# A change to a kernel

A Trainium2 kernel in Tile for eight cores. Each change is traced through the code before it is run; then its result is given, and at the end why.

## The inputs

From the reference program:

~~~python
kernel_name = 'mk_seq_postln_d1_jaxref_r4_87d275'
~~~

The reference program's inputs, by name, type and shape, before any split over the cores:

~~~text
L0_attn_u: bfloat16 [2, 2048, 512]
L0_attn_W_in: bfloat16 [2184, 512]
L0_attn_conv_w: bfloat16 [1152, 4]
L0_attn_conv_b: bfloat16 [1152]
L0_attn_dt_bias: bfloat16 [8]
L0_attn_A_log: bfloat16 [8]
L0_attn_D: bfloat16 [8]
L0_attn_norm_w: bfloat16 [1024]
L0_attn_W_out: bfloat16 [512, 1024]
L0_ffn_W_up: bfloat16 [2048, 512]
L0_ffn_W_gate: bfloat16 [2048, 512]
L0_ffn_W_down: bfloat16 [512, 2048]
~~~

## The kernel

This version passes the check below. Lines that stand in the diff are not repeated here, as marked.

~~~python
import numpy as np
import ml_dtypes
import concourse.bass as bass
import concourse.tile as tile
from concourse import mybir
from concourse.kernels.custom_comms.mesh import tile_mesh_allgather_device
BF = mybir.dt.bfloat16
F32 = mybir.dt.float32
ACT = mybir.ActivationFunctionType
ALU = mybir.AluOpType
GROUPS = [list(range(8))]
ALL8 = ("core_a", "core_b", "hbm")
def input_shard_spec():
    return {
        "L0_attn_u": ("core_a", None, None),
        "L0_attn_W_out": (None, ALL8),
        "L0_attn_norm_w": (ALL8,),
        "L0_ffn_W_up": (ALL8, None),
        "L0_ffn_W_gate": (ALL8, None),
        "L0_ffn_W_down": (None, ALL8),
    }
def _tables():
    i = np.arange(128)
    ident = np.eye(128)
    tri_gt = (i[:, None] > i[None, :]) * 1.0
    tri_le = (i[:, None] <= i[None, :]) * 1.0
    ones = np.ones((128, 128))
    dup_b = ((i[:, None] < 64) & (i[:, None] == i[None, :] % 64)) * 1.0
    dup_c = ((i[:, None] >= 64) & (i[:, None] - 64 == i[None, :] % 64)) * 1.0
    cst = np.concatenate([ident, tri_gt, tri_le, ones, dup_b, dup_c], axis=1)
# ... lines 31 to 42 stand in the diff
    win = ins["L0_attn_W_in"]
# ... lines 44 to 55 stand in the diff
        cp = es.enter_context(tc.tile_pool(name="cp", bufs=1))
        wk = es.enter_context(tc.tile_pool(name="wk", bufs=2))
        pp = es.enter_context(tc.tile_pool(name="pp", bufs=6, space=bass.MemoryType.PSUM))
        ps = es.enter_context(tc.tile_pool(name="ps", bufs=2, space=bass.MemoryType.PSUM))
        def big(shape=(128, 512), dt=F32, name="pbig"):
            return pp.tile(list(shape), dt, tag="big", name=name)
        def small(shape, dt=F32, name="psml"):
            return ps.tile(list(shape), dt, tag="sml", name=name)
        def ct(shape, dt, name, tag=None):
# ... lines 65 to 96 stand in the diff
            for w in range(2):
                nc.gpsimd.dma_start(
                    out=cb_bc[half * 64:half * 64 + 64, w:w + 1],
                    in_=cbv[1024 + w * 64:1088 + w * 64][:, None],
# ... lines 101 to 162 stand in the diff
        mxd = ct([128, 4, 8], F32, "mxd")
        nc.vector.tensor_scalar(mxd[:], xdt[:], 0.0, None, op0=ALU.max)
# ... lines 165 to 183 stand in the diff
        nc.vector.tensor_copy(dec[64:128, :, :], ewp[64:128, 1, :, :, 1])
        pd = ct([128, 5, 4], F32, "pd")
# ... lines 186 to 265 stand in the diff
                for i in range(4):
                    for k in range(4):
                        nc.tensor.matmul(
                            pm[:, i * 128:(i + 1) * 128],
                            xT[:, hf * 4 + i, 1 + k + c * 128:129 + k + c * 128],
                            dg[:, hf * 4 + i, k, :],
                            start=False, stop=(k == 3 and i == 3),
                        )
# ... lines 274 to 286 stand in the diff
                nc.tensor.matmul(pS[o:o + 64, h // 2, :], Bw[:, c, h, :], xtok[:, c, h * 128:(h + 1) * 128], start=True, stop=True)
            dst = Tt[:, 0:512].rearrange("p (g q) -> p g q", g=4) if c == 3 else Pl[:, c + 1, :, :]
            if c == 0:
                nc.vector.tensor_copy(dst, pS[:])
# ... lines 291 to 354 stand in the diff
            nc.vector.bn_aggr(mv[:], st[:])
            rs = wk.tile([128, 1], F32, name="rs", tag="rs")
# ... lines 357 to 398 stand in the diff
~~~

## The check

Each version is built for the chip and then run in the instruction-level simulator with its race detector on. The run must end, and the outputs must be finite and agree with the reference within bounds. A version can fail by a data race, a semaphore race, a deadlock, NaN or inf, wrong values, a read of memory that it has not written, or a refusal by the build. The simulator fills memory that was never written with NaN and refuses most reads of bytes that still belong to an earlier tile. Tile gives a tile its slot at its first write; tiles of one tag take their slots in the order in which the code first writes them, while other ready work may be reordered; a deadlock over slots is found when the kernel is built.

## Change 1, to the kernel above

~~~diff
--- before.py
+++ after.py
@@ -31,12 +31,16 @@
     per = np.zeros((8, 128, 32), np.float32)
     for r in range(8):
         per[r, :, 0] = 1.0 if r % 4 else 0.0
-        for j in range(8):
-            m = 1.0 if (j // 4 == r // 4 and j < r) else 0.0
-            per[r, :, 1 + j] = m
-            per[r, :, 9 + j] = 1.0 - m
+        for j in range(3):
+            m = 1.0 if j < r % 4 else 0.0
+            per[r, :, 4 + 4 * j:8 + 4 * j] = m
+            per[r, :, 16 + 4 * j:20 + 4 * j] = 1.0 - m
     return cst.astype(ml_dtypes.bfloat16), per
+NWARM = 9
 def kernel(tc, ins, outs):
+    with tc.manual_schedule():
+        _kernel(tc, ins, outs)
+def _kernel(tc, ins, outs):
     nc = tc.nc
     out = outs[0]
     u_d = ins["L0_attn_u"]
@@ -44,12 +48,6 @@
     cst_np, per_np = _tables()
     cst_d = nc.inline_tensor(cst_np, name="cst_tab")
     per_d = nc.inline_tensor(per_np, name="per_tab")
-    pid_sp = nc.sync.partition_id()
-    q_sp = nc.sync.snap((pid_sp & 3) * 512)
-    h_sp = nc.sync.snap(((pid_sp + 3) & 3) * 512 + 496)
-    pid_g = nc.gpsimd.partition_id()
-    pid_a = nc.scalar.partition_id()
-    q_a = nc.scalar.snap((pid_a & 3) * 512)
     u2 = u_d.rearrange("b l d -> (b l) d")
     from contextlib import ExitStack
     with ExitStack() as es:
@@ -65,32 +63,41 @@
             return cp.tile(list(shape), dt, name=name, tag=tag or name)
         uT = ct([128, 4, 512], BF, "uT")
         uTh = ct([128, 4, 16], BF, "uTh")
-        wTd = ct([128, 4, 16], BF, "wTd")
-        wTb = ct([128, 4, 128], BF, "wTb")
+        wTb = ct([128, 4, 144], BF, "wTb")
         wTx = ct([128, 4, 1024], BF, "wTx", "t_wTx")
         wTz = ct([128, 4, 1024], BF, "wTz", "t_wTz")
-        nc.sync.dma_start_transpose(uT[:], u2[bass.ds(q_sp, 512), :])
-        nc.sync.dma_start_transpose(wTd[:], win[2168:2184, :])
-        nc.sync.dma_start_transpose(wTb[:], win[2048:2176, :])
-        nc.sync.dma_start_transpose(uTh[:], u2[bass.ds(h_sp, 16), :])
+        pid_a = nc.scalar.partition_id()
+        q_a = nc.scalar.snap((pid_a & 3) * 512)
+        h_a = nc.scalar.snap(((pid_a + 3) & 3) * 512 + 496)
+        nc.sync.dma_start_transpose(wTb[:], win[2040:2184, :])
+        nc.scalar.dma_start_transpose(uT[:], u2[bass.ds(q_a, 512), :])
         for q in range(4):
             nc.sync.dma_start_transpose(wTx[:, :, q * 256:(q + 1) * 256], win[1024 + q * 256:1280 + q * 256, :])
+        nc.scalar.dma_start_transpose(uTh[:], u2[bass.ds(h_a, 16), :])
         for q in range(4):
             nc.sync.dma_start_transpose(wTz[:, :, q * 256:(q + 1) * 256], win[q * 256:256 + q * 256, :])
         cst = ct([128, 6, 128], BF, "cst")
-        nc.scalar.dma_start(out=cst[:], in_=cst_d[:, :].rearrange("p (a b) -> p a b", a=6))
+        nc.gpsimd.dma_start(out=cst[:], in_=cst_d[:, :].rearrange("p (a b) -> p a b", a=6))
         ident, tri_gt, tri_le, ones = cst[:, 0, :], cst[:, 1, :], cst[:, 2, :], cst[:, 3, :]
         dup_b, dup_c = cst[:, 4, :], cst[:, 5, :]
+        cw = ct([128, 9, 4], BF, "cw")
+        nc.gpsimd.dma_start(out=cw[:], in_=ins["L0_attn_conv_w"].rearrange("(a p) k -> p a k", p=128))
         rows = ct([128, 24], BF, "rows")
         nc.gpsimd.dma_start(out=rows[:, 0:8], in_=ins["L0_attn_dt_bias"][None, :].to_broadcast([128, 8]))
         nc.gpsimd.dma_start(out=rows[:, 8:16], in_=ins["L0_attn_A_log"][None, :].to_broadcast([128, 8]))
         nc.gpsimd.dma_start(out=rows[:, 16:24], in_=ins["L0_attn_D"][None, :].to_broadcast([128, 8]))
+        pid_g = nc.gpsimd.partition_id()
         per = ct([128, 32], F32, "per")
         nc.gpsimd.dma_start(out=per[:], in_=per_d[bass.ds(pid_g, 1), :, :].rearrange("o p f -> (o p) f"))
-        cw = ct([128, 9, 4], BF, "cw")
-        nc.scalar.dma_start(out=cw[:], in_=ins["L0_attn_conv_w"].rearrange("(a p) k -> p a k", p=128))
+        wun = ct([128, 2, 512], BF, "wun")
+        wgn = ct([128, 2, 512], BF, "wgn")
+        wdn = ct([128, 4, 256], BF, "wdn")
+        won = ct([128, 4, 128], BF, "won")
+        nc.scalar.dma_start(out=wun[:], in_=ins["L0_ffn_W_up"].rearrange("(a p) d -> p a d", p=128))
+        nc.scalar.dma_start(out=wgn[:], in_=ins["L0_ffn_W_gate"].rearrange("(a p) d -> p a d", p=128))
+        nc.scalar.dma_start(out=wdn[:], in_=ins["L0_ffn_W_down"].rearrange("(a p) d -> p a d", p=128))
         cb_row = ct([1, 1152], BF, "cb_row")
-        nc.scalar.dma_start(out=cb_row[:], in_=ins["L0_attn_conv_b"][None, :])
+        nc.gpsimd.dma_start(out=cb_row[:], in_=ins["L0_attn_conv_b"][None, :])
         cb_bc = ct([128, 2], BF, "cb_bc")
         cbv = ins["L0_attn_conv_b"]
         for half in range(2):
@@ -101,62 +108,53 @@
                 )
         nw = ct([128, 1], BF, "nw")
         nc.gpsimd.dma_start(out=nw[:], in_=ins["L0_attn_norm_w"][:, None])
-        wun = ct([128, 2, 512], BF, "wun")
-        wgn = ct([128, 2, 512], BF, "wgn")
-        wdn = ct([128, 4, 256], BF, "wdn")
-        won = ct([128, 4, 128], BF, "won")
-        nc.scalar.dma_start(out=wun[:], in_=ins["L0_ffn_W_up"].rearrange("(a p) d -> p a d", p=128))
-        nc.scalar.dma_start(out=wgn[:], in_=ins["L0_ffn_W_gate"].rearrange("(a p) d -> p a d", p=128))
-        nc.scalar.dma_start(out=wdn[:], in_=ins["L0_ffn_W_down"].rearrange("(a p) d -> p a d", p=128))
-        nc.scalar.dma_start(out=won[:], in_=ins["L0_attn_W_out"].rearrange("(a p) d -> p a d", p=128))
+        nc.gpsimd.dma_start(out=won[:], in_=ins["L0_attn_W_out"].rearrange("(a p) d -> p a d", p=128))
         un = ct([128, 4, 512], BF, "un")
-        nc.scalar.dma_start(out=un[:], in_=u2[bass.ds(q_a, 512), :].rearrange("(a p) d -> p a d", p=128))
+        wrm = ct([128, 512], BF, "wrm", "Gm")
+        nc.vector.memset(wrm[:], 0.0)
+        onesf = ct([128, 128], F32, "onesf")
+        nc.vector.memset(onesf[:], 1.0)
+        pwm = big(name="pwm")
+        for _ in range(NWARM):
+            nc.tensor.matmul(pwm[:], wrm[:, 0:128], wrm[:], start=True, stop=True)
+        pid_v = nc.vector.partition_id()
+        b_v = nc.vector.snap(pid_v & 4)
+        cwf = ct([128, 9, 4], F32, "cwf")
+        nc.vector.tensor_copy(cwf[:], cw[:])
+        tgf = ct([128, 128], F32, "tgf")
+        nc.vector.tensor_copy(tgf[:], tri_gt)
         rf = ct([128, 24], F32, "rf")
         nc.vector.tensor_copy(rf[:], rows[:])
         negA = ct([128, 8], F32, "negA")
         nc.scalar.activation(negA[:], rf[:, 8:16], ACT.Exp)
-        nc.vector.tensor_scalar(negA[:], negA[:], -1.0, None, op0=ALU.mult)
-        cwf = ct([128, 9, 4], F32, "cwf")
-        nc.vector.tensor_copy(cwf[:], cw[:])
-        cbf = ct([128, 2], F32, "cbf")
-        nc.vector.tensor_copy(cbf[:], cb_bc[:])
-        nwf = ct([128, 1], F32, "nwf")
-        nc.vector.tensor_copy(nwf[:], nw[:])
-        asum = ct([128, 3], F32, "asum")
-        junk = wk.tile([128, 1024], BF, name="junk", tag="junk")
-        for i, t in enumerate((wun, wgn, wdn)):
-            nc.scalar.activation(junk[:], t[:].rearrange("p a b -> p (a b)"), ACT.Abs, accum_out=asum[:, i:i + 1])
-        onesf = ct([128, 128], F32, "onesf")
-        nc.vector.memset(onesf[:], 1.0)
-        ps_s = small([1, 3], name="ps_s")
-        nc.tensor.matmul(ps_s[:], onesf[:, 0:1], asum[:], start=True, stop=True)
-        srow = ct([1, 8], F32, "srow")
-        nc.vector.memset(srow[:], 0.0)
-        nc.vector.tensor_copy(srow[:, 0:3], ps_s[:])
-        wug = ct([128, 2, 4, 256], BF, "wug")
-        wds = ct([128, 2, 512], BF, "wds")
-        wos = ct([128, 512], BF, "wos")
-        for w, t in enumerate((wun, wgn)):
-            pt = big([128, 4, 256], BF, "pt")
-            for k in range(4):
-                for a in range(2):
-                    nc.tensor.transpose(pt[:, k, a * 128:(a + 1) * 128], t[:, a, k * 128:(k + 1) * 128], ident)
-            nc.vector.tensor_copy(wug[:, w, :, :], pt[:])
-        pt = big([128, 2, 512], BF, "pt")
-        for a in range(2):
-            for k in range(4):
-                nc.tensor.transpose(pt[:, a, k * 128:(k + 1) * 128], wdn[:, k, a * 128:(a + 1) * 128], ident)
-        nc.vector.tensor_copy(wds[:], pt[:])
-        pt = big([128, 512], BF, "pt")
+        dg = ct([128, 8, 4, 128], BF, "dg")
+        dgb = ct([128, 4, 128], BF, "dgb")
+        dgc = ct([128, 4, 128], BF, "dgc")
         for k in range(4):
-            nc.tensor.transpose(pt[:, k * 128:(k + 1) * 128], won[:, k, :], ident)
-        nc.vector.tensor_scalar(wos[:], pt[:], nwf[:], None, op0=ALU.mult)
+            nc.vector.tensor_scalar(dgb[:, k, :], dup_b, cwf[:, 8, k:k + 1], None, op0=ALU.mult)
+            nc.vector.tensor_scalar(dgc[:, k, :], dup_c, cwf[:, 8, k:k + 1], None, op0=ALU.mult)
+        def pool_dg(i):
+            for k in range(4):
+                nc.gpsimd.tensor_scalar(dg[:, i, k, :], ident, cwf[:, i, k:k + 1], 1.0, op0=ALU.mult, op1=ALU.mult)
+        for i in range(5):
+            pool_dg(i)
         mhalf = ct([128, 4], F32, "mhalf")
         nc.gpsimd.memset(mhalf[:], -0.5)
+        xT = ct([128, 9, 516], BF, "xT", "t_xT")
         ps_dt = small([128, 4, 8], name="ps_dt")
         for c in range(4):
             for k in range(4):
-                nc.tensor.matmul(ps_dt[:, c, :], uT[:, k, c * 128:(c + 1) * 128], wTd[:, k, 8:16], start=k == 0, stop=k == 3)
+                nc.tensor.matmul(ps_dt[:, c, :], uT[:, k, c * 128:(c + 1) * 128], wTb[:, k, 136:144], start=k == 0, stop=k == 3)
+        ps_h = small([128, 9, 4], name="ps_h")
+        def inproj(i):
+            w, o = (wTb, 8) if i == 8 else (wTx, i * 128)
+            pm = big(name="pm")
+            for k in range(4):
+                nc.tensor.matmul(pm[:], w[:, k, o:o + 128], uT[:, k, :], start=k == 0, stop=k == 3)
+            for k in range(4):
+                nc.tensor.matmul(ps_h[:, i, :], w[:, k, o:o + 128], uTh[:, k, 12:16], start=k == 0, stop=k == 3)
+            return pm
+        pm8 = inproj(8)
         xdt = ct([128, 4, 8], F32, "xdt")
         nc.vector.tensor_tensor(xdt[:], ps_dt[:], rf[:, None, 0:8].to_broadcast([128, 4, 8]), ALU.add)
         axdt = ct([128, 4, 8], F32, "axdt")
@@ -165,19 +163,86 @@
         nc.vector.scalar_tensor_tensor(axdt[:], xdt[:], 0.0, mxd[:], op0=ALU.min, op1=ALU.subtract)
         nc.scalar.activation(axdt[:], axdt[:], ACT.Exp)
         nc.scalar.activation(axdt[:], axdt[:], ACT.Ln, bias=1.0)
+        nc.vector.tensor_copy(xT[:, 8, 4:516], pm8[:])
+        nc.vector.tensor_scalar(xT[:, 8, 0:4], ps_h[:, 8, :], per[:, 0:1], None, op0=ALU.mult)
+        pms = [inproj(0), inproj(1)]
         dt = ct([128, 4, 8], F32, "dt")
         nc.vector.tensor_tensor(dt[:], mxd[:], axdt[:], ALU.add)
         dA = ct([128, 4, 8], F32, "dA")
-        nc.vector.tensor_tensor(dA[:], dt[:], negA[:, None, :].to_broadcast([128, 4, 8]), ALU.mult)
-        tgf = ct([128, 128], F32, "tgf")
-        nc.vector.tensor_copy(tgf[:], tri_gt)
+        nc.vector.scalar_tensor_tensor(dA[:], dt[:], -1.0, negA[:, None, :].to_broadcast([128, 4, 8]), op0=ALU.mult, op1=ALU.mult)
+        rts = []
+        def build_rt(c):
+            rt = wk.tile([128, 8, 128], BF, name="rt", tag="rt")
+            for h in range(8):
+                nc.vector.tensor_scalar(rt[:, h, :], tri_le, dA[:, c, h:h + 1], None, op0=ALU.mult)
+            return rt
+        rt = build_rt(0)
         ps_w = small([128, 2, 32], name="ps_w")
         nc.tensor.matmul(ps_w[:, 0, :], tgf[:], dA[:].rearrange("p c h -> p (c h)"), start=True, stop=True)
         nc.tensor.matmul(ps_w[:, 1, :], onesf[:], dA[:].rearrange("p c h -> p (c h)"), start=True, stop=True)
         ew = ct([128, 2, 4, 8], F32, "ew")
         nc.scalar.activation(ew[:].rearrange("p a c h -> p (a c h)"), ps_w[:].rearrange("p a c -> p (a c)"), ACT.Exp)
+        for i in (0, 1):
+            nc.scalar.copy(xT[:, i, 4:516], pms[i][:])
+        asum = ct([128, 3], F32, "asum")
+        junk = wk.tile([128, 1024], BF, name="junk", tag="junk")
+        L = ct([128, 4, 8, 128], BF, "L", "t_L")
+        ec = ct([128, 4, 4, 128], BF, "ec")
+        for c in range(4):
+            pls = []
+            for g in range(2):
+                pl = big([128, 4, 128], name="pl")
+                nc.tensor.matmul(pl[:], tri_gt, rt[:, g * 4:(g + 1) * 4, :], start=True, stop=True)
+                pls.append(pl)
+            rtp = rt[:].rearrange("p (g e) s -> p g e s", e=2)
+            pe = big([128, 4, 128], name="pe")
+            nc.tensor.matmul(pe[0:64], ones[:, 0:64], rtp[:, :, 0, :], start=True, stop=True)
+            nc.tensor.matmul(pe[64:128], ones[:, 0:64], rtp[:, :, 1, :], start=True, stop=True)
+            if c < 3:
+                rt = build_rt(c + 1)
+                for i in (2 + 2 * c, 3 + 2 * c):
+                    pm = inproj(i)
+                    nc.vector.tensor_copy(xT[:, i, 4:516], pm[:])
+            for g in range(2):
+                nc.scalar.activation(L[:, c, g * 4:(g + 1) * 4, :], pls[g][:], ACT.Exp)
+            nc.scalar.activation(ec[:, c, :, :], pe[:], ACT.Exp)
+            if c < 3:
+                t = (wun, wgn, wdn)[c]
+                nc.scalar.activation(junk[:], t[:].rearrange("p a b -> p (a b)"), ACT.Abs, accum_out=asum[:, c:c + 1])
+        nc.vector.tensor_scalar(xT[:, 0:8, 0:4], ps_h[:, 0:8, :], per[:, 0:1], None, op0=ALU.mult)
         wv = ct([128, 4, 8], F32, "wv")
         nc.vector.tensor_tensor(wv[:], ew[:, 0, :, :], dt[:], ALU.mult)
+        gate = ct([128, 16], F32, "gate")
+        nc.vector.tensor_copy(gate[:, 0:4], wTx[:, 0, 0:1024:256])
+        nc.vector.tensor_copy(gate[:, 4:8], wTz[:, 0, 0:1024:256])
+        nc.vector.tensor_copy(gate[:, 8:9], uTh[:, 0, 0:1])
+        nc.vector.tensor_copy(gate[:, 9:10], uT[:, 0, 0:1])
+        nc.vector.tensor_copy(gate[:, 10:11], wTb[:, 0, 0:1])
+        sall = ct([8, 8], F32, "sall")
+        nc.vector.tensor_copy(sall[:], gate[0:8, 3:11])
+        srow = ct([1, 8], F32, "srow")
+        nc.vector.tensor_copy(srow[:], gate[0:1, 3:11])
+        ps_s = small([1, 3], name="ps_s")
+        nc.tensor.matmul(ps_s[:], onesf[:, 0:1], asum[:], start=True, stop=True)
+        nc.vector.tensor_copy(srow[:, 0:3], ps_s[:])
+        tile_mesh_allgather_device(tc, sall[:], srow[:], "R p f -> S (R p) f", replica_groups=GROUPS)
+        nc.scalar.dma_start(out=un[:], in_=u2[bass.ds(q_a, 512), :].rearrange("(a p) d -> p a d", p=128))
+        cbf = ct([128, 2], F32, "cbf")
+        nc.vector.tensor_copy(cbf[:], cb_bc[:])
+        BT = ct([128, 512], BF, "BT")
+        CT = ct([128, 512], BF, "CT")
+        for w, (dd, o) in enumerate(((dgb, BT), (dgc, CT))):
+            pm = big(name="pm")
+            for k in range(4):
+                nc.tensor.matmul(pm[:], dd[:, k, :], xT[:, 8, 1 + k:513 + k], start=k == 0, stop=k == 3)
+            nc.scalar.activation(o[:], pm[:], ACT.Silu, bias=cbf[:, w:w + 1])
+        Btok = ct([128, 4, 64], BF, "Btok")
+        pm = big([128, 4, 64], name="pm")
+        for c in range(4):
+            nc.tensor.matmul(pm[:, c, :], ones[0:1, :], cb_row[:, 1024:1088], start=True, stop=False)
+            for k in range(4):
+                nc.tensor.matmul(pm[:, c, :], xT[:, 8, 1 + k + c * 128:129 + k + c * 128], dgb[:, k, 0:64], start=False, stop=k == 3)
+        nc.scalar.activation(Btok[:], pm[:], ACT.Silu)
         dec = ct([128, 4, 4], F32, "dec")
         ewp = ew[:].rearrange("p a c (g e) -> p a c g e", e=2)
         nc.vector.tensor_copy(dec[0:64, :, :], ewp[0:64, 1, :, :, 0])
@@ -186,80 +251,17 @@
         nc.vector.memset(pd[:, 0, :], 1.0)
         for c in range(4):
             nc.vector.tensor_tensor(pd[:, c + 1, :], pd[:, c, :], dec[:, c, :], ALU.mult)
-        L = ct([128, 4, 8, 128], BF, "L")
-        ec = ct([128, 4, 4, 128], BF, "ec")
-        for c in range(4):
-            rt = wk.tile([128, 8, 128], BF, name="rt", tag="rt")
-            for h in range(8):
-                nc.vector.tensor_scalar(rt[:, h, :], tri_le, dA[:, c, h:h + 1], None, op0=ALU.mult)
-            for g in range(2):
-                pl = big([128, 4, 128], name="pl")
-                nc.tensor.matmul(pl[:], tri_gt, rt[:, g * 4:(g + 1) * 4, :], start=True, stop=True)
-                nc.scalar.activation(L[:, c, g * 4:(g + 1) * 4, :], pl[:], ACT.Exp)
-            rtp = rt[:].rearrange("p (g e) s -> p g e s", e=2)
-            pe = big([128, 4, 128], name="pe")
-            nc.tensor.matmul(pe[0:64], ones[:, 0:64], rtp[:, :, 0, :], start=True, stop=True)
-            nc.tensor.matmul(pe[64:128], ones[:, 0:64], rtp[:, :, 1, :], start=True, stop=True)
-            nc.scalar.activation(ec[:, c, :, :], pe[:], ACT.Exp)
-        sall = ct([8, 8], F32, "sall")
-        tile_mesh_allgather_device(tc, sall[:], srow[:], "R p f -> S (R p) f", replica_groups=GROUPS)
-        ps_sc = small([128, 3], name="ps_sc")
-        nc.tensor.matmul(ps_sc[:], onesf[0:8, :], sall[:, 0:3], start=True, stop=True)
-        sc = ct([128, 3], F32, "sc")
-        nc.vector.tensor_scalar(sc[:], ps_sc[:], 1.0 / (2048 * 512), 1e-8, op0=ALU.mult, op1=ALU.add)
-        isc = ct([128, 3], F32, "isc")
-        nc.vector.reciprocal(isc[:], sc[:])
-        sgd = ct([128, 1], F32, "sgd")
-        nc.vector.tensor_tensor(sgd[:], sc[:, 1:2], sc[:, 2:3], ALU.mult)
-        for i, v in enumerate((wug[:, 0, :, :].rearrange("p a b -> p (a b)"), wug[:, 1, :, :].rearrange("p a b -> p (a b)"), wds[:].rearrange("p a b -> p (a b)"))):
-            nc.vector.tensor_scalar(v, v, isc[:, i:i + 1], 192.0, op0=ALU.mult, op1=ALU.add)
-            nc.vector.tensor_scalar(v, v, 192.0, 1.0, op0=ALU.subtract, op1=ALU.min)
-            nc.vector.tensor_scalar(v, v, -1.0, None, op0=ALU.max)
-        wo_all = ct([128, 8, 512], BF, "wo_all")
-        tile_mesh_allgather_device(tc, wo_all[:], wos[:], "R p f -> S p R f", replica_groups=GROUPS)
-        wug_all = ct([128, 8, 2, 4, 256], BF, "wug_all", "big32")
-        tile_mesh_allgather_device(
-            tc, wug_all[:].rearrange("p r a b c -> p r (a b c)"), wug[:].rearrange("p a b c -> p (a b c)"), "R p f -> S p R f", replica_groups=GROUPS)
-        xT = ct([128, 9, 516], BF, "xT", "t_xT")
-        ps_h = small([128, 9, 4], name="ps_h")
-        for i in range(9):
-            w = wTb if i == 8 else wTx
-            o = 0 if i == 8 else i * 128
-            pm = big(name="pm")
-            for k in range(4):
-                nc.tensor.matmul(pm[:], w[:, k, o:o + 128], uT[:, k, :], start=k == 0, stop=k == 3)
-            for k in range(4):
-                nc.tensor.matmul(ps_h[:, i, :], w[:, k, o:o + 128], uTh[:, k, 12:16], start=k == 0, stop=k == 3)
-            if i % 2:
-                nc.scalar.copy(xT[:, i, 4:516], pm[:])
-            else:
-                nc.vector.tensor_copy(xT[:, i, 4:516], pm[:])
-        nc.vector.tensor_scalar(xT[:, :, 0:4], ps_h[:], per[:, 0:1], None, op0=ALU.mult)
-        dg = ct([128, 8, 4, 128], BF, "dg")
-        for i in range(8):
-            for k in range(4):
-                nc.gpsimd.tensor_scalar(dg[:, i, k, :], ident, cwf[:, i, k:k + 1], None, op0=ALU.mult)
-        dgb = ct([128, 4, 128], BF, "dgb")
-        dgc = ct([128, 4, 128], BF, "dgc")
-        for k in range(4):
-            nc.gpsimd.tensor_scalar(dgb[:, k, :], dup_b, cwf[:, 8, k:k + 1], None, op0=ALU.mult)
-            nc.gpsimd.tensor_scalar(dgc[:, k, :], dup_c, cwf[:, 8, k:k + 1], None, op0=ALU.mult)
-        BT = ct([128, 512], BF, "BT")
-        CT = ct([128, 512], BF, "CT")
-        for w, (dd, o) in enumerate(((dgb, BT), (dgc, CT))):
-            pm = big(name="pm")
-            for k in range(4):
-                nc.tensor.matmul(pm[:], dd[:, k, :], xT[:, 8, 1 + k:513 + k], start=k == 0, stop=k == 3)
-            nc.scalar.activation(o[:], pm[:], ACT.Silu, bias=cbf[:, w:w + 1])
-        Btok = ct([128, 4, 64], BF, "Btok")
-        pm = big([128, 4, 64], name="pm")
-        for c in range(4):
-            nc.tensor.matmul(pm[:, c, :], ones[0:1, :], cb_row[:, 1024:1088], start=True, stop=False)
-            for k in range(4):
-                nc.tensor.matmul(pm[:, c, :], xT[:, 8, 1 + k + c * 128:129 + k + c * 128], dgb[:, k, 0:64], start=False, stop=k == 3)
-        nc.scalar.activation(Btok[:], pm[:], ACT.Silu)
-        xtok = ct([128, 4, 1024], BF, "xtok")
-        for c in range(4):
+        Bw = ct([128, 4, 8, 64], BF, "Bw")
+        for c in range(4):
+            nc.vector.tensor_tensor(
+                Bw[:, c, :, :],
+                Btok[:, c, None, :].to_broadcast([128, 8, 64]),
+                wv[:, c, :, None].to_broadcast([128, 8, 64]),
+                ALU.mult)
+        for i in range(5, 8):
+            pool_dg(i)
+        xtok = ct([128, 4, 1024], BF, "xtok", "t_xtok")
+        def conv_x(c):
             for hf in range(2):
                 pm = big(name="pm")
                 nc.tensor.matmul(pm[:], ones[0:1, :], cb_row[:, hf * 512:(hf + 1) * 512], start=True, stop=False)
@@ -274,13 +276,8 @@
                 nc.scalar.activation(xtok[:, c, hf * 512:(hf + 1) * 512], pm[:], ACT.Silu)
         Pl = ct([128, 4, 4, 128], BF, "Pl")
         Tt = ct([128, 516], BF, "Tt")
-        Bw = ct([128, 4, 8, 64], BF, "Bw")
-        for c in range(4):
-            nc.vector.tensor_tensor(
-                Bw[:, c, :, :],
-                Btok[:, c, None, :].to_broadcast([128, 8, 64]),
-                wv[:, c, :, None].to_broadcast([128, 8, 64]),
-                ALU.mult)
+        nc.vector.tensor_copy(Tt[:, 512:516], pd[:, 4, :])
+        def state(c):
             pS = big([128, 4, 128], name="pS")
             for h in range(8):
                 o = (h % 2) * 64
@@ -291,64 +288,133 @@
             else:
                 for g in range(4):
                     nc.vector.scalar_tensor_tensor(dst[:, g, :], Pl[:, c, g, :], dec[:, c, g:g + 1], pS[:, g, :], op0=ALU.mult, op1=ALU.add)
-        nc.vector.tensor_copy(Tt[:, 512:516], pd[:, 4, :])
-        Tall = ct([128, 8, 516], BF, "Tall")
+        def make_M(c):
+            for h in range(8):
+                nc.vector.scalar_tensor_tensor(L[:, c, h, :], L[:, c, h, :], dt[:, c, h:h + 1], Gm[:, c, :], op0=ALU.mult, op1=ALU.mult)
+            nc.vector.tensor_tensor(ec[:, c, :, :], ec[:, c, :, :], CT[:, None, c * 128:(c + 1) * 128].to_broadcast([128, 4, 128]), ALU.mult)
+        conv_x(0)
+        pG = big([128, 4, 128], name="pG")
+        for c in range(4):
+            nc.tensor.matmul(pG[:, c, :], BT[0:64, c * 128:(c + 1) * 128], CT[0:64, c * 128:(c + 1) * 128], start=True, stop=True)
+        Gm = ct([128, 4, 128], BF, "Gm")
+        nc.vector.tensor_tensor(Gm[:], pG[:], tri_le[:, None, :].to_broadcast([128, 4, 128]), ALU.mult)
+        make_M(0)
+        wug = ct([128, 2, 4, 256], BF, "wug")
+        wds = ct([128, 2, 512], BF, "wds")
+        wos = ct([128, 512], BF, "wos")
+        ps_sc = small([128, 3], name="ps_sc")
+        nc.tensor.matmul(ps_sc[:], onesf[0:8, :], sall[:, 0:3], start=True, stop=True)
+        sc = ct([128, 3], F32, "sc")
+        nc.vector.tensor_scalar(sc[:], ps_sc[:], 1.0 / (2048 * 512), 1e-8, op0=ALU.mult, op1=ALU.add)
+        isc = ct([128, 3], F32, "isc")
+        nc.vector.reciprocal(isc[:], sc[:])
+        sgd = ct([128, 1], F32, "sgd")
+        nc.vector.tensor_tensor(sgd[:], sc[:, 1:2], sc[:, 2:3], ALU.mult)
+        c192 = ct([128, 1], F32, "c192")
+        nc.vector.memset(c192[:], 192.0)
+        nwf = ct([128, 1], F32, "nwf")
+        nc.vector.tensor_copy(nwf[:], nw[:])
+        pt = big([128, 512], BF, "pt")
+        for k in range(4):
+            nc.tensor.transpose(pt[:, k * 128:(k + 1) * 128], won[:, k, :], ident)
+        nc.vector.tensor_scalar(wos[:], pt[:], nwf[:], None, op0=ALU.mult)
+        wo_all = ct([128, 8, 512], BF, "wo_all")
+        tile_mesh_allgather_device(tc, wo_all[:], wos[:], "R p f -> S p R f", replica_groups=GROUPS)
+        def tern(v):
+            nc.vector.tensor_scalar(v, v, 193.0, 191.0, op0=ALU.min, op1=ALU.max)
+            nc.vector.tensor_scalar(v, v, 192.0, None, op0=ALU.subtract)
+        conv_x(1)
+        for w, t in enumerate((wun, wgn)):
+            pt = big([128, 4, 256], BF, "pt")
+            for k in range(4):
+                for a in range(2):
+                    nc.tensor.transpose(pt[:, k, a * 128:(a + 1) * 128], t[:, a, k * 128:(k + 1) * 128], ident)
+            nc.scalar.activation(wug[:, w, :, :], pt[:], ACT.Identity, bias=c192[:], scale=isc[:, w:w + 1])
+        for w in range(2):
+            tern(wug[:, w, :, :].rearrange("p a b -> p (a b)"))
+        wug_all = ct([128, 8, 2, 4, 256], BF, "wug_all")
+        tile_mesh_allgather_device(
+            tc, wug_all[:].rearrange("p r a b c -> p r (a b c)"), wug[:].rearrange("p a b c -> p (a b c)"), "R p f -> S p R f", replica_groups=GROUPS)
+        state(0)
+        conv_x(2)
+        state(1)
+        pt = big([128, 2, 512], BF, "pt")
+        for a in range(2):
+            for k in range(4):
+                nc.tensor.transpose(pt[:, a, k * 128:(k + 1) * 128], wdn[:, k, a * 128:(a + 1) * 128], ident)
+        nc.scalar.activation(wds[:], pt[:], ACT.Identity, bias=c192[:], scale=isc[:, 2:3])
+        make_M(1)
+        conv_x(3)
+        state(2)
+        tern(wds[:].rearrange("p a b -> p (a b)"))
+        zs = ct([128, 8, 512], BF, "zs", "t_zs")
+        def zproj(i):
+            pm = big(name="pm")
+            for k in range(4):
+                nc.tensor.matmul(pm[:], wTz[:, k, i * 128:(i + 1) * 128], uT[:, k, :], start=k == 0, stop=k == 3)
+            nc.scalar.activation(zs[:, i, :], pm[:], ACT.Silu)
+        zproj(0)
+        state(3)
+        Tall = ct([128, 8, 516], BF, "Tall", "t_Tall")
         tile_mesh_allgather_device(tc, Tall[:], Tt[:], "R p f -> S p R f", replica_groups=GROUPS)
         wd_all = ct([128, 8, 2, 512], BF, "wd_all")
         tile_mesh_allgather_device(
             tc, wd_all[:].rearrange("p r a b -> p r (a b)"), wds[:].rearrange("p a b -> p (a b)"), "R p f -> S p R f", replica_groups=GROUPS)
-        zs = ct([128, 8, 512], BF, "zs")
-        for i in range(8):
-            pm = big(name="pm")
-            for k in range(4):
-                nc.tensor.matmul(pm[:], wTz[:, k, i * 128:(i + 1) * 128], uT[:, k, :], start=k == 0, stop=k == 3)
-            nc.scalar.activation(zs[:, i, :], pm[:], ACT.Silu)
-        pG = big([128, 4, 128], name="pG")
-        for c in range(4):
-            nc.tensor.matmul(pG[:, c, :], BT[0:64, c * 128:(c + 1) * 128], CT[0:64, c * 128:(c + 1) * 128], start=True, stop=True)
-        Gm = ct([128, 4, 128], BF, "Gm")
-        nc.vector.tensor_tensor(Gm[:], pG[:], tri_le[:, None, :].to_broadcast([128, 4, 128]), ALU.mult)
-        for c in range(4):
-            for h in range(8):
-                nc.vector.scalar_tensor_tensor(L[:, c, h, :], L[:, c, h, :], dt[:, c, h:h + 1], Gm[:, c, :], op0=ALU.mult, op1=ALU.mult)
-            nc.vector.tensor_tensor(ec[:, c, :, :], ec[:, c, :, :], CT[:, None, c * 128:(c + 1) * 128].to_broadcast([128, 4, 128]), ALU.mult)
+        for i in range(1, 8):
+            zproj(i)
+        make_M(2)
+        make_M(3)
         DI = ct([128, 8, 128], BF, "DI")
         for h in range(8):
-            nc.gpsimd.tensor_scalar(DI[:, h, :], ident, rf[:, 16 + h:17 + h], None, op0=ALU.mult)
-        gk = ct([128, 8, 4], F32, "gk")
-        for j in range(7):
-            nc.vector.tensor_scalar(gk[:, j, :], Tall[:, j, 512:516], per[:, 1 + j:2 + j], per[:, 9 + j:10 + j], op0=ALU.mult, op1=ALU.add)
+            nc.vector.tensor_scalar(DI[:, h, :], ident, rf[:, 16 + h:17 + h], None, op0=ALU.mult)
+        Tv = Tall[:, bass.ds(b_v, 3), :]
+        gk = ct([128, 3, 4], F32, "gk")
+        mm = per[:, 4:16].rearrange("p (j g) -> p j g", j=3)
+        om = per[:, 16:28].rearrange("p (j g) -> p j g", j=3)
+        nc.vector.tensor_tensor(gk[:], Tv[:, :, 512:516], mm, ALU.mult)
+        nc.vector.tensor_tensor(gk[:], gk[:], om, ALU.add)
+        cf = ct([128, 3, 4], F32, "cf")
+        nc.vector.tensor_copy(cf[:, 2, :], mm[:, 2, :])
+        nc.vector.tensor_tensor(cf[:, 1, :], gk[:, 2, :], mm[:, 1, :], ALU.mult)
+        nc.vector.tensor_tensor(cf[:, 0, :], gk[:, 1, :], gk[:, 2, :], ALU.mult)
+        nc.vector.tensor_tensor(cf[:, 0, :], cf[:, 0, :], mm[:, 0, :], ALU.mult)
         Pin = ct([128, 4, 128], F32, "Pin")
-        nc.vector.memset(Pin[:], 0.0)
-        for j in range(7):
-            tmpT = wk.tile([128, 512], BF, name="tmpT", tag="tmpT")
-            nc.vector.tensor_scalar(tmpT[:], Tall[:, j, 0:512], per[:, 1 + j:2 + j], None, op0=ALU.mult)
+        for j in range(3):
             for g in range(4):
-                nc.vector.scalar_tensor_tensor(Pin[:, g, :], Pin[:, g, :], gk[:, j, g:g + 1], tmpT[:, g * 128:(g + 1) * 128], op0=ALU.mult, op1=ALU.add)
-        nc.vector.tensor_copy(Pl[:, 0, :, :], Pin[:])
+                src = Tall[:, bass.ds(b_v + j, 1), g * 128:(g + 1) * 128].rearrange("p o q -> p (o q)")
+                if j == 0:
+                    nc.vector.tensor_scalar(Pin[:, g, :], src, cf[:, j, g:g + 1], None, op0=ALU.mult)
+                else:
+                    dst = Pl[:, 0, g, :] if j == 2 else Pin[:, g, :]
+                    nc.vector.scalar_tensor_tensor(dst, src, cf[:, j, g:g + 1], Pin[:, g, :], op0=ALU.mult, op1=ALU.add)
         for c in range(1, 4):
             for g in range(4):
-                nc.vector.scalar_tensor_tensor(Pl[:, c, g, :], Pin[:, g, :], pd[:, c, g:g + 1], Pl[:, c, g, :], op0=ALU.mult, op1=ALU.add)
+                nc.vector.scalar_tensor_tensor(Pl[:, c, g, :], Pl[:, 0, g, :], pd[:, c, g:g + 1], Pl[:, c, g, :], op0=ALU.mult, op1=ALU.add)
         yg = ct([128, 8, 512], BF, "yg", "t_wTx")
         sq = ct([128, 8, 512], BF, "sq", "t_wTz")
         ps_v = small([128, 4], name="ps_v")
-        for h in range(8):
+        def y_diag(h):
             py = big(name="py")
+            for c in range(4):
+                s = slice(c * 128, (c + 1) * 128)
+                nc.tensor.matmul(py[:, s], xtok[:, c, h * 128:(h + 1) * 128], L[:, c, h, :], start=c == 0, stop=False)
+                nc.tensor.matmul(py[:, s], xtok[:, c, h * 128:(h + 1) * 128], DI[:, h, :], start=False, stop=False)
+            return py
+        def y_off(h, py):
             o = (h % 2) * 64
             for c in range(4):
                 s = slice(c * 128, (c + 1) * 128)
-                nc.tensor.matmul(py[:, s], xtok[:, c, h * 128:(h + 1) * 128], L[:, c, h, :], start=True, stop=False)
-                nc.tensor.matmul(py[:, s], xtok[:, c, h * 128:(h + 1) * 128], DI[:, h, :], start=False, stop=False)
-                nc.tensor.matmul(py[:, s], Pl[o:o + 64, c, h // 2, :], ec[o:o + 64, c, h // 2, :], start=False, stop=True)
+                nc.tensor.matmul(py[:, s], Pl[o:o + 64, c, h // 2, :], ec[o:o + 64, c, h // 2, :], start=False, stop=c == 3)
             nc.vector.tensor_tensor(yg[:, h, :], py[:], zs[:, h, :], ALU.mult)
-            nc.gpsimd.tensor_tensor(sq[:, h, :], yg[:, h, :], yg[:, h, :], ALU.mult)
-        for c in range(4):
-            for h in range(8):
-                nc.tensor.matmul(ps_v[:, c:c + 1], sq[:, h, c * 128:(c + 1) * 128], ones[:, 0:1], start=h == 0, stop=h == 7)
-        rr = ct([128, 4], F32, "rr")
-        nc.vector.tensor_scalar(rr[:], ps_v[:], 1.0 / 1024, 1e-5, op0=ALU.mult, op1=ALU.add)
-        nc.gpsimd.tensor_tensor(rr[:], rr[:], mhalf[:], ALU.pow)
-        def layernorm(dst, src, nm):
+            nc.scalar.activation(sq[:, h, :], yg[:, h, :], ACT.Square)
+        pys = [y_diag(h) for h in range(6)]
+        for h in range(2):
+            y_off(h, pys[h])
+        for h in range(6, 8):
+            pys.append(y_diag(h))
+        for h in range(2, 8):
+            y_off(h, pys[h])
+        def layernorm(dst, src):
             st = wk.tile([128, 6], F32, name="st", tag="st")
             mv = wk.tile([128, 2], F32, name="mv", tag="mv")
             nc.vector.bn_stats(st[:], src)
@@ -357,42 +423,61 @@
             nc.vector.tensor_scalar(rs[:], mv[:, 1:2], 1e-5, None, op0=ALU.add)
             nc.gpsimd.tensor_tensor(rs[:], rs[:], mhalf[:, 0:1], ALU.pow)
             nc.vector.tensor_scalar(dst, src, mv[:, 0:1], rs[:], op0=ALU.subtract, op1=ALU.mult)
-        x1 = ct([128, 4, 512], BF, "x1", "Pl")
+        x1 = ct([128, 4, 512], BF, "x1")
         x1T = ct([128, 4, 512], BF, "x1T", "ec")
+        rr = ct([128, 4], F32, "rr")
         for c in range(4):
             po = big(name="po")
             for h in range(8):
                 nc.tensor.matmul(po[:], yg[:, h, c * 128:(c + 1) * 128], wo_all[:, h, :], start=h == 0, stop=h == 7)
+            if c == 0:
+                for cc in range(4):
+                    for h in range(8):
+                        nc.tensor.matmul(ps_v[:, cc:cc + 1], sq[:, h, cc * 128:(cc + 1) * 128], ones[:, 0:1], start=h == 0, stop=h == 7)
+                nc.vector.tensor_scalar(rr[:], ps_v[:], 1.0 / 1024, 1e-5, op0=ALU.mult, op1=ALU.add)
+                nc.gpsimd.tensor_tensor(rr[:], rr[:], mhalf[:], ALU.pow)
             hh = wk.tile([128, 512], F32, name="hh", tag="hh")
             nc.vector.scalar_tensor_tensor(hh[:], po[:], rr[:, c:c + 1], un[:, c, :], op0=ALU.mult, op1=ALU.add)
-            layernorm(x1[:, c, :], hh[:], "a")
+            layernorm(x1[:, c, :], hh[:])
+        def x1_transpose(c):
             ptx = big([128, 4, 128], BF, "ptx")
             for k in range(4):
                 nc.tensor.transpose(ptx[:, k, :], x1[:, c, k * 128:(k + 1) * 128], ident)
             nc.scalar.copy(x1T[:, :, c * 128:(c + 1) * 128], ptx[:])
         hT = ct([128, 16, 512], BF, "hT", "t_xT")
-        for et in range(16):
+        def upgate(et, pu, pg, sl):
             r, a = et // 2, et % 2
-            pu = big(name="pu")
-            pg = big(name="pg")
-            for k in range(4):
-                nc.tensor.matmul(pu[:], wug_all[:, r, 0, k, a * 128:(a + 1) * 128], x1T[:, k, :], start=k == 0, stop=k == 3)
-            for k in range(4):
-                nc.tensor.matmul(pg[:], wug_all[:, r, 1, k, a * 128:(a + 1) * 128], x1T[:, k, :], start=k == 0, stop=k == 3)
+            for w, p in enumerate((pu, pg)):
+                for k in range(4):
+                    nc.tensor.matmul(p[:, sl], wug_all[:, r, w, k, a * 128:(a + 1) * 128], x1T[:, k, sl], start=k == 0, stop=k == 3)
+        def act(et, pu, pg):
             sl = wk.tile([128, 512], BF, name="sl", tag="sl")
             nc.scalar.activation(sl[:], pu[:], ACT.Silu, scale=sc[:, 0:1])
             nc.vector.tensor_tensor(hT[:, et, :], pg[:], sl[:], ALU.mult)
+        lo, hi = slice(0, 256), slice(256, 512)
+        x1_transpose(0)
+        x1_transpose(1)
+        pug = [(big(name="pu"), big(name="pg")) for _ in range(2)]
+        for et in range(2):
+            upgate(et, *pug[et], lo)
+        x1_transpose(2)
+        x1_transpose(3)
+        for et in range(2):
+            upgate(et, *pug[et], hi)
+            act(et, *pug[et])
+        for et in range(2, 16):
+            pu, pg = big(name="pu"), big(name="pg")
+            upgate(et, pu, pg, slice(0, 512))
+            act(et, pu, pg)
         fin = ct([128, 4, 512], BF, "fin", "Bw")
-        fin_all = ct([128, 8, 4, 512], BF, "fin_all", "big32")
-        ov = out.rearrange("b l d -> (b l) d").rearrange("(r t p) d -> p r t d", r=8, p=128)
+        ov = out.rearrange("b l d -> (b l) d").rearrange("(r t p) d -> p t r d", r=8, p=128)
         for c in range(4):
             pf = big(name="pf")
             for et in range(16):
                 nc.tensor.matmul(pf[:], hT[:, et, c * 128:(c + 1) * 128], wd_all[:, et // 2, et % 2, :], start=et == 0, stop=et == 15)
             hh = wk.tile([128, 512], F32, name="hh", tag="hh")
             nc.vector.scalar_tensor_tensor(hh[:], pf[:], sgd[:], x1[:, c, :], op0=ALU.mult, op1=ALU.add)
-            layernorm(fin[:, c, :], hh[:], "b")
-        tile_mesh_allgather_device(
-            tc, fin_all[:].rearrange("p r t d -> p r (t d)"), fin[:].rearrange("p t d -> p (t d)"), "R p f -> S p R f", replica_groups=GROUPS)
-        for r in range(8):
-            nc.sync.dma_start(out=ov[:, r, :, :], in_=fin_all[:, r, :, :])
+            layernorm(fin[:, c, :], hh[:])
+            fa = ct([128, 8, 512], BF, "fa%d" % c, ("t_L", "t_xtok", "t_zs", "t_Tall")[c])
+            tile_mesh_allgather_device(tc, fa[:], fin[:, c, :], "R p f -> S p R f", replica_groups=GROUPS)
+            nc.sync.dma_start(out=ov[:, c, :, :], in_=fa[:])
~~~

### Trace

1. The hunks, in order.
 - `per`: columns 4:16 hold masks and 16:28 their complements. `kernel` wraps `_kernel` in `tc.manual_schedule()`.
 - Register snaps move to scalar; `wTd` folds into `wTb` [128,4,144].
 - `uT` and `uTh` transposes go to scalar; constant loads move to gpsimd; `un` is loaded later.
 - New `wrm` (tag "Gm"), `pwm` warm-up matmuls and `b_v`; `dg` 0..4, `dgb`, `dgc` are built early.
 - `inproj` interleaves with `L`/`ec`; `ps_h` stays live longer (tag sml, 2 slots).
 - `gate` feeds `sall`/`srow` before the first gather.
 - `conv_x`, `state`, `make_M`, `zproj` become functions; quantization moves to scalar plus `tern`.
 - The cross-core prefix uses three dynamic slots of `Tall`.
 - `y_diag`/`y_off` hold six PSUM tiles; up/gate is split into lo and hi for et 0 and 1.
 - The output gather becomes four, into `fa0..3` on tags t_L, t_xtok, t_zs, t_Tall.

2. Is `wTb` indexed correctly? It takes `win[2040:2184,:]`, 144 rows. Index 8 is row 2048, so 8:136 is 2048..2175, the old `wTb`. 136:144 is 2176..2183; the old `wTd[8:16]` from 2168 gave the same. 144 is 9×16 and a row is 288 B = 9×32, which meets the multiple-of-16 and 32-byte rules of the Trainium skill's DMA page. The indices match.

3. Do transposes on SP and ACT corrupt each other? Order: wTb (sync), uT (scalar), wTx×4 (sync), uTh (scalar), wTz×4 (sync). The skill's DMA page says that two transposing streams in flight corrupt both outputs unless the later waits for the earlier's full count. Tile inserts that serialization for crossbar streams. Manual ordering fixes issue order; no printed line switches off its dependency waits. No cycle forms, since each waits only on an earlier one.

4. Can remote writes meet a transpose? `gate` reads `wTx[:,0,0:1024:256]`, one column from each 256-column DMA, likewise `wTz`, then `uTh`, `uT`, `wTb`: eleven columns, 0..10. `sall[:]` copies `gate[0:8,3:11]`, eight columns, all written; 11:16 are never read. `sall`, the gather's destination, and `srow` thus follow all transposes on each core. `srow[:,0:3]` is then replaced by `ps_s`, and only `sall[:,0:3]` is used.

5. sml slots: ps_dt, ps_h, ps_w, ps_s, ps_sc, ps_v over two. ps_dt is read by `xdt` before ps_w's first write. ps_w is read by `ew`, and ps_h by `xT[:, 0:8, 0:4]`, before ps_s. ps_s is read before ps_sc; ps_v comes last. No later tile needs a slot held by a reader behind it.

6. ps_h contents: `start=k == 0` at column i clears the bits of its bank, not the data; each four-matmul group finishes before the next opens. The i=8 columns are read early by Vector while PE goes on to i=0 in the same bank; Tile tracks dependencies by bank, so the accesses are ordered. Columns 0:8 are written by i=0,1 and then 2,3 / 4,5 / 6,7 at c=0,1,2, before their read.

7. big slots, six. pwm, pm8, pm0, pm1 come first. At c=0, pls (2), pe and one pm are live, after the scalar copies of pm0/pm1. At c=3 three are live. `pys` for h=0..5 takes all six; `y_off` 0 and 1 release two by their `yg` reads before `y_diag(6)` and (7). In the MLP, pu/pg twice make four, plus one `ptx`. Does a seventh ever have to exist? No.

8. Is `start=c==0` in `y_diag` sound? Slice 0 with start clears the bits of the whole bank. The first xtok×L matmul for c=1 has start=False, finds clear bits in columns 128:256 and overwrites; the DI matmul adds. c=3 goes likewise. `y_off` adds with set bits, closing at c==3, and `yg` reads afterwards. The PSUM page gives exactly this idiom for disjoint columns: start only on the first matmul in the bank. NaN fill is overwritten, not added.

9. lo/hi: hi's start clears bits while lo's group is complete and its data stay. lo needs x1T columns 0:256, from transposes 0 and 1. `act` runs after hi.

10. Prefix. The old recurrence is Pin = Pin·gk_j + m_j·T_j. Unrolled: cf2=m2, cf1=gk2·m1, cf0=gk1·gk2·m0, as coded. For r=5, `b_v`=4, r%4=1: m=(1,0,0), gk1=gk2=1, cf=(1,0,0), so slot 4 alone. For r=0 all are zero. For r=3: m all 1, slots 0..2. Index reach is 4+3=7 ≤ 8. `Pl[:,0]` is written at j==2 before its use as Pin for c=1..3; the bf16 rounding of that factor is small. The `"p o q -> p (o q)"` merge has a size-1 o, which holds no stride of consequence.

11. Sign: `negA` is now exp(A_log) and dA = dt·(-1)·negA, unchanged in value. softplus is unchanged.

12. Quantization: scalar Identity with bias 192 and scale isc writes bf16, whose spacing in [128,256) is 1, so 191, 192, 193 are the rounding; values below 128 or above 256 clip. `tern` clips to 191..193 then subtracts 192: -1, 0, 1. The old path rounded at 192 in fp32-to-bf16 the same way. `c192`, `isc` are written before.

13. First writers: dg 0..4 and 5..7 both precede conv_x(0); `Gm` precedes make_M(0); make_M(2), (3) and `DI` precede `y_diag`; `un` is loaded before `hh`; `wos` follows `nwf`; `Tt[:,512:516]` and state(3) precede the Tall gather. Gpsimd operands (`dg`, `rs`, `rr`) are all SBUF.

14. Shared tags: wrm→Gm after the warm matmuls; wTx→yg after inproj(7) and gate; wTz→sq after zproj(7); xT→hT after conv_x(3); ec→x1T after y_off; Bw→fin after state(3). fa0..3 need 8192 B against 8192, 8192, 8192, 8256, and L, xtok, zs, Tall are last read by y_diag, y_off or the prefix. A peer's early write into `fa` would matter; a collective's ready signals follow the local slot release, and every core runs the same order.

15. Output: `ov[:, c]` is p r d, matching `fa` [128,8,512]; row (r,t,p) is unchanged. Growth: `x1` gains 4096 B, `tmpT` drops 2048 B; the full sum is near 203 KB against about 212,800 B, about 9 KB spare.

16. Nothing found fails. The riskiest access is the un-started column slices in `y_diag`, closed by `start=c == 0` clearing the whole bank first. Remaining doubt: builder acceptance of the 144-row transpose and of the dynamic Vector slices, and the unprinted internals of the gathers. The forecast is a pass.

Verdict before the run: it passes the check (chance of passing: 75 in 100).

### Result

The version passed the check.

## Why change 1 passed

A near version read memory that it had not written, or went out of bounds:

~~~text
concourse.bass_interp.WorkerFailure: Worker process crashed during simulation: 1 (exit code 1), 2 (exit code 1), 3 (exit code 1), 4 (exit code 1), 5 (exit code 1), 6 (exit code 1), 7 (exit code 1), 8 (exit code 1)
Worker 1 raised RuntimeError: Attempt to read data for sbuf tensor gate_426 (id: 49) accessed memory that's partially uninitialized
(The other workers' errors are in this exception's `raised`, and on stderr.)
~~~

From that version to this one:

~~~diff
--- before.py
+++ after.py
@@ -220,5 +220,5 @@
         nc.vector.tensor_copy(gate[:, 10:11], wTb[:, 0, 0:1])
         sall = ct([8, 8], F32, "sall")
-        nc.vector.tensor_copy(sall[:], gate[0:8, 4:12])
+        nc.vector.tensor_copy(sall[:], gate[0:8, 3:11])
         srow = ct([1, 8], F32, "srow")
         nc.vector.tensor_copy(srow[:], gate[0:1, 3:11])
@@ -398,5 +398,5 @@
             for c in range(4):
                 s = slice(c * 128, (c + 1) * 128)
-                nc.tensor.matmul(py[:, s], xtok[:, c, h * 128:(h + 1) * 128], L[:, c, h, :], start=True, stop=False)
+                nc.tensor.matmul(py[:, s], xtok[:, c, h * 128:(h + 1) * 128], L[:, c, h, :], start=c == 0, stop=False)
                 nc.tensor.matmul(py[:, s], xtok[:, c, h * 128:(h + 1) * 128], DI[:, h, :], start=False, stop=False)
             return py
@@ -405,5 +405,5 @@
             for c in range(4):
                 s = slice(c * 128, (c + 1) * 128)
-                nc.tensor.matmul(py[:, s], Pl[o:o + 64, c, h // 2, :], ec[o:o + 64, c, h // 2, :], start=False, stop=True)
+                nc.tensor.matmul(py[:, s], Pl[o:o + 64, c, h // 2, :], ec[o:o + 64, c, h // 2, :], start=False, stop=c == 3)
             nc.vector.tensor_tensor(yg[:, h, :], py[:], zs[:, h, :], ALU.mult)
             nc.scalar.activation(sq[:, h, :], yg[:, h, :], ACT.Square)
~~~

The place most easily broken is the small `gate` tile. It is allocated `[128, 16]`, but only columns 0 to 10 are written: `gate[:, 0:4]`, `gate[:, 4:8]`, then one column each at 8, 9 and 10. The line that keeps the reads inside is `nc.vector.tensor_copy(sall[:], gate[0:8, 3:11])`: eight columns, 3 to 10, all written. `srow` reads the same range on one partition.

The near version had `gate[0:8, 4:12]`, which takes in column 11, never written. Its message names `gate_426` as "partially uninitialized", and only that copy among the differing lines reads `gate`; so the pair is fixed by the diff. The rule is the check's own: memory not written may as a rule not be read.

The near version also had `start=True` on every column slice in `y_diag`. On a chip each later slice's start there clears the bank's bits, so `y_off`, which runs after all four, would overwrite slices 0 to 2 instead of adding, by the PSUM page's first_mm rule; its run stopped earlier, so that fault is not run. Here `start=c == 0` clears once, and the later slices overwrite, then add.

On a chip. No chip run of this version is shown, and a pass in the simulator leaves that open.

The trace in hindsight. The forecast was right. Step 4 decided it, by counting eleven written columns against 3:11; step 8 closed the second place that differs.

Step 12's "values below 128 or above 256 clip" is true but understated: `tern` clips to 191 and 193, so everything outside that range is clipped, as the step's next sentence says.

Step 7's "At c=3 three are live" is true, since no `inproj` runs there; at c=0 to 2, two `pls`, `pe` and `pm` make four, and six is enough.

Step 15's "near 203 KB" has no printed sum behind it, and step 14's ready-signal claim rests on unprinted gather code. The result settles the doubts about the 144-row transpose and dynamic slices for the build and simulator only.

To carry over. When a tile is filled column by column and read as one slice, count the written columns against the slice's end; when accumulation groups in the same quadrants of one bank are split into a first pass and a later adding pass, check that only the first matmul there has start.
